# Rescheduled adaLN + 2:4 sparse FFN kernel: one-gather mixing weights with a vector transpose, a three-deep PSUM ring, early down projections, and an fp32 split tail for the last unit

A Trainium2 kernel in raw Bass, reviewed for correctness before it was run.

## The reference

~~~python
import numpy as np
import jax
import jax.numpy as jnp
def _softmax(x, axis=-1):
    return jax.nn.softmax(x, axis=axis)
def _gelu(x):
    return jax.nn.gelu(x, approximate=True)
def _silu(x):
    return jax.nn.silu(x)
def _sigmoid(x):
    return jax.nn.sigmoid(x)
def _layernorm(x, axis=-1, eps=1e-05):
    m = jnp.mean(x, axis=axis, keepdims=True)
    v = jnp.var(x, axis=axis, keepdims=True)
    return (x - m) / jnp.sqrt(v + eps)
def _scatter_add(tgt, idx, src, axis=0):
    return tgt.at[idx].add(src)
def _segment_sum(src, seg, n):
    return jax.ops.segment_sum(src, seg, n)
kernel_name = 'mk_adaln_ffn_d1_seqx_r8_c01dde'
def setup_inputs(seed: int=0):
    np.random.seed(seed)
    _w = jnp.asarray
    def _rec_inputs():
        import jax
        import jax.numpy as jnp
        _rk = jax.random.key(seed)
        x = -7.109e-05 + 0.9999 * jax.random.normal(jax.random.fold_in(_rk, 1), (32, 32, 256), jnp.float32)
        _lenS = 32 - jax.random.randint(jax.random.fold_in(_rk, 7), (32,), 0, max(1, 32 // 4) + 1, jnp.int32)
        _lenS2 = 32 - jax.random.randint(jax.random.fold_in(_rk, 8), (32,), 0, max(1, 32 // 4) + 1, jnp.int32)
        itok_B_1_198 = jax.random.randint(jax.random.fold_in(_rk, 11), (32,), 1, 199, jnp.int32)
        return (x, itok_B_1_198)
    x, itok_B_1_198 = _rec_inputs()
    def _L0_cond_setup():
        import jax, jax.numpy as jnp
        import numpy as np
        B, C, T = (128, 32, 256)
        S, D = (200, 32)
        key = jax.random.key(seed)
        k1, k2, k3 = jax.random.split(key, 3)
        x = jax.random.normal(k1, (B, C, T), dtype=jnp.float32)
        conditions = jax.random.randint(k2, (B,), 0, S, dtype=jnp.int64)
        weights = jax.random.normal(k3, (S, C, D), dtype=jnp.float32) / jnp.sqrt(jnp.float32(C))
        return {'x': x, 'conditions': conditions, 'weights': weights}
    _L0_cond_all = _L0_cond_setup()
    _L0_cond_in = {k: v for k, v in _L0_cond_all.items() if k in ('weights',)}
    del _L0_cond_all
    def _L0_ffn_setup():
        import jax, jax.numpy as jnp
        import numpy as np
        def _sparsify_2to4(h):
            B, S, I = h.shape
            g = h.reshape(B, S, I // 4, 4)
            a = jnp.abs(g)
            _, idx = jax.lax.top_k(a, 2)
            pos = jnp.arange(4)
            mask = (pos == idx[..., 0:1]) | (pos == idx[..., 1:2])
            return (g * mask.astype(g.dtype)).reshape(B, S, I)
        key = jax.random.key(seed)
        k1, k2, k3, k4 = jax.random.split(key, 4)
        B, S, H, I = (4, 256, 256, 1024)
        x = jax.random.normal(k1, (B, S, H), dtype=jnp.float32)
        w_gate = jax.random.normal(k2, (H, I), dtype=jnp.float32) / np.sqrt(H)
        w_up = jax.random.normal(k3, (H, I), dtype=jnp.float32) / np.sqrt(H)
        w_down = jax.random.normal(k4, (I, H), dtype=jnp.float32) / np.sqrt(I)
        return {'x': x, 'w_gate': w_gate, 'w_up': w_up, 'w_down': w_down}
    _L0_ffn_all = _L0_ffn_setup()
    _L0_ffn_in = {k: v for k, v in _L0_ffn_all.items() if k in ('w_gate', 'w_up', 'w_down')}
    del _L0_ffn_all
    return {'x': x, 'itok_B_1_198': itok_B_1_198, 'L0_cond_weights': _L0_cond_in['weights'], 'L0_ffn_w_gate': _L0_ffn_in['w_gate'], 'L0_ffn_w_up': _L0_ffn_in['w_up'], 'L0_ffn_w_down': _L0_ffn_in['w_down']}
def reference(x, itok_B_1_198, L0_cond_weights, L0_ffn_w_gate, L0_ffn_w_up, L0_ffn_w_down):
    import jax
    import jax.numpy as jnp
    def _L0_cond_ref(x, conditions, weights):
        import jax, jax.numpy as jnp
        import numpy as np
        B, C, T = (128, 32, 256)
        S, D = (200, 32)
        w = weights[conditions]
        return jnp.einsum('bct,bcd->bdt', x, w)
    def _L0_ffn_ref(x, w_gate, w_up, w_down):
        import jax, jax.numpy as jnp
        import numpy as np
        def _sparsify_2to4(h):
            B, S, I = h.shape
            g = h.reshape(B, S, I // 4, 4)
            a = jnp.abs(g)
            _, idx = jax.lax.top_k(a, 2)
            pos = jnp.arange(4)
            mask = (pos == idx[..., 0:1]) | (pos == idx[..., 1:2])
            return (g * mask.astype(g.dtype)).reshape(B, S, I)
        h = jax.nn.silu(jnp.einsum('bsh,hi->bsi', x, w_gate)) * jnp.einsum('bsh,hi->bsi', x, w_up)
        h_sparse = _sparsify_2to4(h)
        return jnp.einsum('bsi,ih->bsh', h_sparse, w_down)
    x = x + _L0_ffn_ref(_L0_cond_ref(x, itok_B_1_198, L0_cond_weights), L0_ffn_w_gate, L0_ffn_w_up, L0_ffn_w_down)
    return x
_drawn_inputs = setup_inputs
def setup_inputs(seed=0):
    import zlib
    import numpy as np
    out = dict(_drawn_inputs(seed))
    spreads = {}
    factors = {}
    for name, (base, spread) in spreads.items():
        noise = np.random.default_rng([zlib.crc32(name.encode()), seed]).standard_normal(out[name].shape)
        drawn = base * np.exp(spread * noise) if base else spread * noise
        out[name] = jnp.asarray(drawn.astype(out[name].dtype))
    for name, factor in factors.items():
        out[name] = (out[name] * factor).astype(out[name].dtype)
    return out
~~~

## The kernel before

This version passed the check below.

~~~python
import concourse.bass as bass
from concourse import mybir
from contextlib import ExitStack
def adaln_ffn(nc: bass.Bass, x: bass.AP, cond: bass.AP, cond_w: bass.AP, w_gate: bass.AP,
              w_up: bass.AP, w_down: bass.AP, out: bass.AP):
    f32 = mybir.dt.float32
    f32r = mybir.dt.float32r
    bf16 = mybir.dt.bfloat16
    i32 = mybir.dt.int32
    ALU = mybir.AluOpType
    ACT = mybir.ActivationFunctionType
    P = 128
    B, C, T = x.shape
    S, _, D = cond_w.shape
    I = w_gate.shape[1]
    NB = P // C
    NG = B // NB
    KT = T // P
    M = 4
    NQ = I // (M * P)
    NH = 2
    TH = B * D // NH
    GH = NG // NH
    UNITS = [(half, q) for half in range(NH) for q in range(NQ)]
    PAIRS = len(UNITS) * M
    RING = 4
    HI, LO = 0, 1
    x_v = x.rearrange("(g b) c t -> (b c) g t", b=NB)
    out_v = out.rearrange("(g b) c t -> (b c) g t", b=NB)
    gate_v = w_gate.rearrange("(k p) (q n) -> p k q n", p=P, q=NQ)
    up_v = w_up.rearrange("(k p) (q n) -> p k q n", p=P, q=NQ)
    down_v = w_down.rearrange("(q p j) h -> p q (j h)", q=NQ, j=M)
    table_v = cond_w.rearrange("s c d -> (s c) d")
    ctx = ExitStack()
    with ctx:
        def sb(name, shape, dt):
            return ctx.enter_context(nc.sbuf_tensor(name, shape, dt))
        def sem(name):
            return ctx.enter_context(nc.semaphore(name))
        x_sb = sb("x_sb", [P, NG, T], f32)
        cond_sb = sb("cond_sb", [P, B], i32)
        chan = sb("chan", [P, 1], f32)
        index = sb("index", [P, NG], i32)
        mix = sb("mix", [P, NG, D], f32)
        mix_diag = sb("mix_diag", [P, NG, NB, D], f32)
        raw_w = [sb("gate_raw", [P, NQ, KT, M * P], f32), sb("up_raw", [P, NQ, KT, M * P], f32)]
        down_raw = sb("down_raw", [P, NQ, M * T], f32)
        w_hl = [sb("gate_hl", [P, 2, NQ, KT, M, P], f32r), sb("up_hl", [P, 2, NQ, KT, M, P], f32r)]
        down_hl = sb("down_hl", [P, NQ, M, 2, T], f32r)
        y_hl = sb("y_hl", [P, 2, NH, KT, TH], f32r)
        silu = sb("silu", [P, 2, TH], f32)
        h = sb("h", [P, 2, M, TH], f32)
        a = sb("a", [P, M, TH], f32)
        wins = sb("wins", [P, 3, 2, TH], bf16)
        sums = sb("sums", [P, 2, 2, TH], bf16)
        count = sb("count", [P, 2, 2, TH], bf16)
        h_hl = sb("h_hl", [P, len(UNITS), 2, M, TH], f32r)
        bank = [ctx.enter_context(nc.psum_tensor(f"bank{i}", [P, TH], f32)) for i in range(2 * RING)]
        cond_in = sem("cond_in")
        x_in = [sem(f"x_in{i}") for i in range(NH)]
        w_in = [[sem(f"gate_in{q}") for q in range(NQ)], [sem(f"up_in{q}") for q in range(NQ)]]
        down_in = sem("down_in")
        chan_done = sem("chan_done")
        index_done = sem("index_done")
        mix_in = [sem(f"mix_in{g}") for g in range(NG)]
        zero_done = sem("zero_done")
        diag_done = sem("diag_done")
        mixed = sem("mixed")
        y_hi = sem("y_hi")
        y_lo = sem("y_lo")
        w_hi = sem("w_hi")
        w_lo = [sem(f"w_lo{q}") for q in range(NQ)]
        down_hi = sem("down_hi")
        down_lo = sem("down_lo")
        pair_done = sem("pair_done")
        silu_done = sem("silu_done")
        h_done = sem("h_done")
        abs_done = sem("abs_done")
        chain = sem("chain")
        masked = sem("masked")
        h_hi = sem("h_hi")
        h_lo = sem("h_lo")
        down_done = sem("down_done")
        out_done = sem("out_done")
        stored = sem("stored")
        block = ctx.enter_context(nc.Block())
        def gate_bank(n):
            return bank[2 * (n % RING)]
        def up_bank(n):
            return bank[2 * (n % RING) + 1]
        def y_bank(half, k):
            return bank[2 * (RING - 1) + k]
        def down_bank(g):
            return bank[g % (2 * RING)]
        W_ORDER = [(q, w) for q in range(NQ) for w in range(2)]
        @block.sync
        def _(sp):
            sp.dma_start(x_sb[:, 0:GH, :], x_v[:, 0:GH, :]).then_inc(x_in[0], 16)
            sp.dma_start(raw_w[1][:, 0], up_v[:, :, 0, :]).then_inc(w_in[1][0], 16)
            sp.dma_start(raw_w[0][:, 1], gate_v[:, :, 1, :]).then_inc(w_in[0][1], 16)
            sp.dma_start(x_sb[:, GH:NG, :], x_v[:, GH:NG, :]).then_inc(x_in[1], 16)
            sp.dma_start(down_raw[:], down_v).then_inc(down_in, 16)
            for g in range(NG):
                sp.wait_ge(out_done, g + 1)
                sp.dma_start(out_v[:, g, :], x_sb[:, g, :]).then_inc(stored, 16)
            sp.wait_ge(stored, 16 * NG)
        @block.gpsimd
        def _(pool):
            pool.iota(chan[:], pattern=[[0, 1]], base=0, channel_multiplier=1,
                      allow_small_or_imprecise_dtypes=True).then_inc(chan_done, 1)
            nc.gpsimd.memset(mix_diag[:], 0.0).then_inc(zero_done, 1)
            pool.wait_ge(index_done, 1)
            for g in range(NG):
                nc.gpsimd.indirect_dma_start(
                    out=mix[:, g, :], out_offset=None, in_=table_v,
                    in_offset=bass.IndirectOffsetOnAxis(ap=index[:, g:g + 1], axis=0),
                ).then_inc(mix_in[g], 16)
            for n, (q, w) in enumerate(W_ORDER):
                if q == 0:
                    continue
                pool.wait_ge(w_in[w][q], 16)
                pool.wait_ge(w_hi, n + 1)
                for k in range(KT):
                    last = nc.gpsimd.tensor_tensor(
                        w_hl[w][:, LO, q, k],
                        raw_w[w][:, q, k].rearrange("p (g j) -> p j g", j=M),
                        w_hl[w][:, HI, q, k].bitcast(f32), ALU.subtract)
                last.then_inc(w_lo[q], 1)
            for q in range(NQ):
                pool.wait_ge(down_hi, q + 1)
                nc.gpsimd.tensor_tensor(
                    down_hl[:, q, :, LO, :], down_raw[:, q].rearrange("p (j h) -> p j h", j=M),
                    down_hl[:, q, :, HI, :].bitcast(f32), ALU.subtract).then_inc(down_lo, 1)
        @block.scalar
        def _(act):
            act.dma_start(cond_sb[:], cond.partition_broadcast(P)).then_inc(cond_in, 16)
            act.dma_start(raw_w[0][:, 0], gate_v[:, :, 0, :]).then_inc(w_in[0][0], 16)
            act.dma_start(raw_w[1][:, 1], up_v[:, :, 1, :]).then_inc(w_in[1][1], 16)
            def high_weights(q, w):
                act.wait_ge(w_in[w][q], 16)
                for k in range(KT):
                    last = nc.scalar.activation(w_hl[w][:, HI, q, k],
                                                raw_w[w][:, q, k].rearrange("p (g j) -> p j g", j=M),
                                                ACT.Copy)
                last.then_inc(w_hi, 1)
            def high_y(half):
                for k in range(KT):
                    act.wait_ge(mixed, KT * half + k + 1)
                    nc.scalar.activation(y_hl[:, HI, half, k], y_bank(half, k)[:], ACT.Copy).then_inc(y_hi, 1)
            def high_down():
                act.wait_ge(down_in, 16)
                for q in range(NQ):
                    nc.scalar.activation(down_hl[:, q, :, HI, :],
                                         down_raw[:, q].rearrange("p (j h) -> p j h", j=M),
                                         ACT.Copy).then_inc(down_hi, 1)
            def gate_silu(n):
                act.wait_ge(pair_done, n + 1)
                if n >= 2:
                    act.wait_ge(h_done, n - 1)
                nc.scalar.activation(silu[:, n % 2], gate_bank(n)[:], ACT.Silu).then_inc(silu_done, 1)
            def absolute(u):
                act.wait_ge(h_done, M * (u + 1))
                if u >= 1:
                    act.wait_ge(masked, u)
                nc.scalar.activation(a[:], h[:, u % 2], ACT.Abs).then_inc(abs_done, 1)
            def high_h(u):
                act.wait_ge(masked, u + 1)
                nc.scalar.activation(h_hl[:, u, HI], h[:, u % 2], ACT.Copy).then_inc(h_hi, 1)
            high_weights(0, 0)
            high_y(0)
            high_weights(0, 1)
            high_weights(1, 0)
            high_weights(1, 1)
            high_y(1)
            for u in range(len(UNITS)):
                for j in range(M):
                    gate_silu(M * u + j)
                    if u >= 1 and j == M - 1:
                        high_h(u - 1)
                absolute(u)
                if u == 0:
                    high_down()
            high_h(len(UNITS) - 1)
        @block.vector
        def _(dve):
            steps = [0]
            def step(instruction):
                steps[0] += 1
                instruction.then_inc(chain, 1)
            def settle():
                dve.wait_ge(chain, steps[0])
            dve.wait_ge(chan_done, 1)
            dve.wait_ge(cond_in, 16)
            cond_v = cond_sb[:].rearrange("p (g b) -> p b g", b=NB)
            for b in range(NB):
                rows = slice(b * C, (b + 1) * C)
                step(nc.vector.tensor_scalar(index[rows, :], cond_v[rows, b, :], float(C), float(-b * C),
                                             ALU.mult, ALU.add))
            settle()
            nc.vector.tensor_scalar(index[:], index[:], chan[:], None, ALU.add).then_inc(index_done, 1)
            def diagonal(half):
                dve.wait_ge(zero_done, 1)
                tiles = slice(half * GH, (half + 1) * GH)
                for g in range(half * GH, (half + 1) * GH):
                    dve.wait_ge(mix_in[g], 16)
                for b in range(NB):
                    rows = slice(b * C, (b + 1) * C)
                    last = nc.vector.tensor_copy(mix_diag[rows, tiles, b, :], mix[rows, tiles, :])
                    last.then_inc(diag_done, 1)
            def low_weights(q, w):
                n = W_ORDER.index((q, w))
                dve.wait_ge(w_in[w][q], 16)
                dve.wait_ge(w_hi, n + 1)
                for k in range(KT):
                    last = nc.vector.tensor_tensor(
                        w_hl[w][:, LO, q, k],
                        raw_w[w][:, q, k].rearrange("p (g j) -> p j g", j=M),
                        w_hl[w][:, HI, q, k].bitcast(f32), ALU.subtract)
                last.then_inc(w_lo[q], 1)
            def low_y(half):
                for k in range(KT):
                    dve.wait_ge(mixed, KT * half + k + 1)
                    dve.wait_ge(y_hi, KT * half + k + 1)
                    nc.vector.tensor_tensor(y_hl[:, LO, half, k], y_bank(half, k)[:],
                                            y_hl[:, HI, half, k].bitcast(f32), ALU.subtract).then_inc(y_lo, 1)
            def product(n):
                u, j = divmod(n, M)
                if j == 0 and u >= 2:
                    dve.wait_ge(h_lo, u - 1)
                dve.wait_ge(silu_done, n + 1)
                nc.vector.tensor_tensor(h[:, u % 2, j], up_bank(n)[:], silu[:, n % 2],
                                        ALU.mult).then_inc(h_done, 1)
            def compare(u):
                dve.wait_ge(abs_done, u + 1)
                if u >= 1:
                    settle()
                step(nc.vector.tensor_tensor(wins[:, 0], a[:, 0:2], a[:, 2:4], ALU.is_ge))
                step(nc.vector.tensor_tensor(wins[:, 1], a[:, 0:2], a[:, 3:1:-1], ALU.is_ge))
                step(nc.vector.tensor_tensor(wins[:, 2], a[:, 0::2], a[:, 1::2], ALU.is_ge))
            def tally(u):
                settle()
                step(nc.vector.tensor_tensor(sums[:, 0], wins[:, 0], wins[:, 1], ALU.add))
                step(nc.vector.tensor_tensor(sums[:, 1], wins[:, 1], wins[:, 0, ::-1], ALU.add))
                settle()
                if u >= 1:
                    dve.wait_ge(masked, u)
                step(nc.vector.tensor_tensor(count[:, 0], sums[:, :, 0], wins[:, 2], ALU.add))
                step(nc.vector.tensor_tensor(count[:, 1], sums[:, :, 1], wins[:, 2], ALU.subtract))
            def mask(u):
                settle()
                hu = h[:, u % 2]
                for j, (cnt, op, bound) in enumerate([(count[:, 0, 0], ALU.is_ge, 2.0),
                                                      (count[:, 1, 0], ALU.is_ge, 1.0),
                                                      (count[:, 1, 1], ALU.is_le, 0.0),
                                                      (count[:, 0, 1], ALU.is_le, 1.0)]):
                    last = nc.vector.scalar_tensor_tensor(hu[:, j], cnt, bound, hu[:, j], op, ALU.mult)
                    if j < M - 1:
                        step(last)
                last.then_inc(masked, 1)
            def low_h(u):
                dve.wait_ge(masked, u + 1)
                dve.wait_ge(h_hi, u + 1)
                nc.vector.tensor_tensor(h_hl[:, u, LO], h[:, u % 2], h_hl[:, u, HI].bitcast(f32),
                                        ALU.subtract).then_inc(h_lo, 1)
            def output(g):
                dve.wait_ge(down_done, g + 1)
                step(nc.vector.tensor_tensor(x_sb[:, g, :], down_bank(g)[:, T:2 * T], x_sb[:, g, :], ALU.add))
                settle()
                nc.vector.tensor_tensor(x_sb[:, g, :], down_bank(g)[:, 0:T], x_sb[:, g, :],
                                        ALU.add).then_inc(out_done, 1)
            diagonal(0)
            low_weights(0, 0)
            low_y(0)
            low_weights(0, 1)
            diagonal(1)
            low_y(1)
            for u in range(len(UNITS) + 1):
                stages = [compare, tally, mask, low_h]
                for j in range(M):
                    if u < len(UNITS):
                        product(M * u + j)
                    if u >= 1:
                        stages[j](u - 1)
            for g in range(NG):
                output(g)
        @block.tensor
        def _(pe):
            def mixing(half):
                pe.wait_ge(x_in[half], 16)
                if half > 0:
                    pe.wait_ge(y_lo, KT * half)
                pe.wait_ge(diag_done, NB * (half + 1))
                for k in range(KT):
                    for i in range(GH):
                        g = half * GH + i
                        last = nc.tensor.matmul(y_bank(half, k)[:, i * P:(i + 1) * P],
                                                x_sb[:, g, k * P:(k + 1) * P],
                                                mix_diag[:, g].rearrange("p b d -> p (b d)"),
                                                start=True, stop=True)
                    last.then_inc(mixed, 1)
            def split_product(dst, stationary, moving):
                terms = [(HI, HI), (HI, LO), (LO, HI)]
                for k in range(KT):
                    for t, (s, m) in enumerate(terms):
                        last = nc.tensor.matmul(dst, stationary(s, k), moving(m, k),
                                                start=(k == 0 and t == 0), stop=(k == KT - 1 and t == 2))
                return last
            def gate_up(n):
                u, j = divmod(n, M)
                half, q = UNITS[u]
                if n >= RING:
                    pe.wait_ge(h_done, n - RING + 1)
                elif n == RING - 1:
                    pe.wait_ge(y_lo, KT * NH)
                if j == 0:
                    pe.wait_ge(y_lo, KT * (half + 1))
                for w, dst in ((0, gate_bank(n)), (1, up_bank(n))):
                    if n == 0 or (j == 0 and half == 0):
                        pe.wait_ge(w_lo[q], w + 1)
                        pe.wait_ge(w_hi, W_ORDER.index((q, w)) + 1)
                    last = split_product(dst[:], lambda s, k: w_hl[w][:, s, q, k, j],
                                         lambda m, k: y_hl[:, m, half, k])
                last.then_inc(pair_done, 1)
            def down(g, qs):
                half, i = divmod(g, GH)
                tokens = slice(i * P, (i + 1) * P)
                for q in qs:
                    u = half * NQ + q
                    pe.wait_ge(h_lo, u + 1)
                    for j in range(M):
                        first, end = q == 0 and j == 0, q == NQ - 1 and j == M - 1
                        nc.tensor.matmul(down_bank(g)[:], h_hl[:, u, HI, j, tokens],
                                         down_hl[:, q, j].rearrange("p s h -> p (s h)"),
                                         start=first, stop=end, skip_group_check=True)
                        last = nc.tensor.matmul(down_bank(g)[:, 0:T], h_hl[:, u, LO, j, tokens],
                                                down_hl[:, q, j, HI], start=False, stop=end,
                                                skip_group_check=True)
                if qs[-1] == NQ - 1:
                    last.then_inc(down_done, 1)
            mixing(0)
            for n in range(PAIRS):
                if n == 2:
                    mixing(1)
                gate_up(n)
            pe.wait_ge(down_lo, NQ)
            for g in range(GH):
                if g == 0:
                    pe.wait_ge(h_done, PAIRS - 2)
                down(g, range(NQ))
            pe.wait_ge(h_done, PAIRS)
            for q in range(NQ):
                for g in range(GH, NG):
                    down(g, [q])
_INS = ["x", "itok_B_1_198", "L0_cond_weights", "L0_ffn_w_gate", "L0_ffn_w_up", "L0_ffn_w_down"]
def kernel(**inputs):
    import numpy as _np
    import concourse.bacc as _bacc
    from concourse import mybir as _mybir
    from concourse.bass_utils import run_bass_kernel_spmd as _run
    nc = _bacc.Bacc("TRN2", target_bir_lowering=False, num_devices=1)
    arrays, args = {}, []
    for name in _INS:
        array = _np.ascontiguousarray(inputs[name])
        arrays[f"in_{name}"] = array
        args.append(nc.dram_tensor(f"in_{name}", array.shape, _mybir.dt.from_np(array.dtype),
                                   kind="ExternalInput").ap())
    out = nc.dram_tensor("out", inputs["x"].shape, _mybir.dt.float32, kind="ExternalOutput").ap()
    adaln_ffn(nc, *args, out)
    result = _run(nc, [arrays], core_ids=[0])
    return result.results[0]["out"]
~~~

## The change

The change shortens the start and the tail of the kernel. One indirect DMA fetches whole condition rows, a 32x32-block vector transpose turns them into the block-diagonal mixing operand, and scratch for both is borrowed from `h` and `a`. The gate/up ring shrinks to three bank pairs, so two banks serve mixing and then down projections that start before the gate/up work ends. The last unit skips its high/low split, uses fp32 matmuls and is masked in two token halves, while dummy matmuls warm the tensor engine.

~~~diff
--- before.py
+++ after.py
@@ -22,48 +22,53 @@
     TH = B * D // NH
     GH = NG // NH
     UNITS = [(half, q) for half in range(NH) for q in range(NQ)]
     PAIRS = len(UNITS) * M
-    RING = 4
+    RING = 3
+    BANKS = 8
+    WARM = 14
+    DOWN_AFTER = {11: [0], 13: [1], 15: [2, 3]}
+    LAST = len(UNITS) - 1
+    TB = TH // 2
     HI, LO = 0, 1
     x_v = x.rearrange("(g b) c t -> (b c) g t", b=NB)
     out_v = out.rearrange("(g b) c t -> (b c) g t", b=NB)
     gate_v = w_gate.rearrange("(k p) (q n) -> p k q n", p=P, q=NQ)
     up_v = w_up.rearrange("(k p) (q n) -> p k q n", p=P, q=NQ)
     down_v = w_down.rearrange("(q p j) h -> p q (j h)", q=NQ, j=M)
-    table_v = cond_w.rearrange("s c d -> (s c) d")
+    table_v = cond_w.rearrange("s c d -> s (c d)")
     ctx = ExitStack()
     with ctx:
         def sb(name, shape, dt):
             return ctx.enter_context(nc.sbuf_tensor(name, shape, dt))
         def sem(name):
             return ctx.enter_context(nc.semaphore(name))
         x_sb = sb("x_sb", [P, NG, T], f32)
-        cond_sb = sb("cond_sb", [P, B], i32)
-        chan = sb("chan", [P, 1], f32)
-        index = sb("index", [P, NG], i32)
-        mix = sb("mix", [P, NG, D], f32)
-        mix_diag = sb("mix_diag", [P, NG, NB, D], f32)
+        cond_sb = sb("cond_sb", [B, 1], i32)
         raw_w = [sb("gate_raw", [P, NQ, KT, M * P], f32), sb("up_raw", [P, NQ, KT, M * P], f32)]
         down_raw = sb("down_raw", [P, NQ, M * T], f32)
         w_hl = [sb("gate_hl", [P, 2, NQ, KT, M, P], f32r), sb("up_hl", [P, 2, NQ, KT, M, P], f32r)]
         down_hl = sb("down_hl", [P, NQ, M, 2, T], f32r)
         y_hl = sb("y_hl", [P, 2, NH, KT, TH], f32r)
-        silu = sb("silu", [P, 2, TH], f32)
+        warm = sb("warm", [P, TH], bf16)
+        silu = sb("silu", [P, 3, TH], f32)
         h = sb("h", [P, 2, M, TH], f32)
-        a = sb("a", [P, M, TH], f32)
+        a = sb("a", [P, 2, M, TH], f32)
+        mix_row = h[0:B, 1, 0:2].rearrange("b m t -> b (m t)")
+        mix_c = h[0:C, 1, 2:4].rearrange("c m t -> c (m t)").rearrange("c (d b) -> c d b", b=B)
+        mix_diag = a[:, 1, 0:2].rearrange("p m t -> p (m t)").rearrange(
+            "p (g b d) -> p g b d", g=NG, b=NB)
         wins = sb("wins", [P, 3, 2, TH], bf16)
         sums = sb("sums", [P, 2, 2, TH], bf16)
         count = sb("count", [P, 2, 2, TH], bf16)
-        h_hl = sb("h_hl", [P, len(UNITS), 2, M, TH], f32r)
-        bank = [ctx.enter_context(nc.psum_tensor(f"bank{i}", [P, TH], f32)) for i in range(2 * RING)]
+        h_hl = sb("h_hl", [P, LAST, 2, M, TH], f32r)
+        bank = [ctx.enter_context(nc.psum_tensor(f"bank{i}", [P, TH], f32)) for i in range(BANKS)]
         cond_in = sem("cond_in")
         x_in = [sem(f"x_in{i}") for i in range(NH)]
         w_in = [[sem(f"gate_in{q}") for q in range(NQ)], [sem(f"up_in{q}") for q in range(NQ)]]
         down_in = sem("down_in")
-        chan_done = sem("chan_done")
-        index_done = sem("index_done")
-        mix_in = [sem(f"mix_in{g}") for g in range(NG)]
+        gather_sent = sem("gather_sent")
+        mix_in = sem("mix_in")
         zero_done = sem("zero_done")
         diag_done = sem("diag_done")
         mixed = sem("mixed")
         y_hi = sem("y_hi")
@@ -81,41 +86,42 @@
         h_hi = sem("h_hi")
         h_lo = sem("h_lo")
         down_done = sem("down_done")
         out_done = sem("out_done")
+        warm_zero = sem("warm_zero")
         stored = sem("stored")
         block = ctx.enter_context(nc.Block())
         def gate_bank(n):
             return bank[2 * (n % RING)]
         def up_bank(n):
             return bank[2 * (n % RING) + 1]
-        def y_bank(half, k):
-            return bank[2 * (RING - 1) + k]
+        def y_bank(k):
+            return bank[2 * RING + k]
         def down_bank(g):
-            return bank[g % (2 * RING)]
+            return bank[2 * RING + g % 2] if g < GH + 2 else bank[2 * ((PAIRS - 3) % RING) + g % 2]
         W_ORDER = [(q, w) for q in range(NQ) for w in range(2)]
         @block.sync
         def _(sp):
+            sp.dma_start(cond_sb[:], cond.rearrange("(b one) -> b one", one=1)).then_inc(cond_in, 16)
             sp.dma_start(x_sb[:, 0:GH, :], x_v[:, 0:GH, :]).then_inc(x_in[0], 16)
-            sp.dma_start(raw_w[1][:, 0], up_v[:, :, 0, :]).then_inc(w_in[1][0], 16)
+            sp.wait_ge(gather_sent, 1)
             sp.dma_start(raw_w[0][:, 1], gate_v[:, :, 1, :]).then_inc(w_in[0][1], 16)
+            sp.dma_start(raw_w[1][:, 1], up_v[:, :, 1, :]).then_inc(w_in[1][1], 16)
             sp.dma_start(x_sb[:, GH:NG, :], x_v[:, GH:NG, :]).then_inc(x_in[1], 16)
             sp.dma_start(down_raw[:], down_v).then_inc(down_in, 16)
             for g in range(NG):
                 sp.wait_ge(out_done, g + 1)
                 sp.dma_start(out_v[:, g, :], x_sb[:, g, :]).then_inc(stored, 16)
             sp.wait_ge(stored, 16 * NG)
         @block.gpsimd
         def _(pool):
-            pool.iota(chan[:], pattern=[[0, 1]], base=0, channel_multiplier=1,
-                      allow_small_or_imprecise_dtypes=True).then_inc(chan_done, 1)
-            nc.gpsimd.memset(mix_diag[:], 0.0).then_inc(zero_done, 1)
-            pool.wait_ge(index_done, 1)
-            for g in range(NG):
-                nc.gpsimd.indirect_dma_start(
-                    out=mix[:, g, :], out_offset=None, in_=table_v,
-                    in_offset=bass.IndirectOffsetOnAxis(ap=index[:, g:g + 1], axis=0),
-                ).then_inc(mix_in[g], 16)
+            nc.gpsimd.memset(warm[:], 0.0).then_inc(warm_zero, 1)
+            pool.wait_ge(cond_in, 16)
+            nc.gpsimd.indirect_dma_start(
+                out=mix_row, out_offset=None, in_=table_v,
+                in_offset=bass.IndirectOffsetOnAxis(ap=cond_sb[:], axis=0),
+                engine_sem=gather_sent,
+            ).then_inc(mix_in, 16)
             for n, (q, w) in enumerate(W_ORDER):
                 if q == 0:
                     continue
                 pool.wait_ge(w_in[w][q], 16)
@@ -132,11 +138,11 @@
                     down_hl[:, q, :, LO, :], down_raw[:, q].rearrange("p (j h) -> p j h", j=M),
                     down_hl[:, q, :, HI, :].bitcast(f32), ALU.subtract).then_inc(down_lo, 1)
         @block.scalar
         def _(act):
-            act.dma_start(cond_sb[:], cond.partition_broadcast(P)).then_inc(cond_in, 16)
             act.dma_start(raw_w[0][:, 0], gate_v[:, :, 0, :]).then_inc(w_in[0][0], 16)
-            act.dma_start(raw_w[1][:, 1], up_v[:, :, 1, :]).then_inc(w_in[1][1], 16)
+            act.wait_ge(gather_sent, 1)
+            act.dma_start(raw_w[1][:, 0], up_v[:, :, 0, :]).then_inc(w_in[1][0], 16)
             def high_weights(q, w):
                 act.wait_ge(w_in[w][q], 16)
                 for k in range(KT):
                     last = nc.scalar.activation(w_hl[w][:, HI, q, k],
@@ -145,68 +151,64 @@
                 last.then_inc(w_hi, 1)
             def high_y(half):
                 for k in range(KT):
                     act.wait_ge(mixed, KT * half + k + 1)
-                    nc.scalar.activation(y_hl[:, HI, half, k], y_bank(half, k)[:], ACT.Copy).then_inc(y_hi, 1)
+                    nc.scalar.activation(y_hl[:, HI, half, k], y_bank(k)[:], ACT.Copy).then_inc(y_hi, 1)
             def high_down():
                 act.wait_ge(down_in, 16)
                 for q in range(NQ):
                     nc.scalar.activation(down_hl[:, q, :, HI, :],
                                          down_raw[:, q].rearrange("p (j h) -> p j h", j=M),
                                          ACT.Copy).then_inc(down_hi, 1)
             def gate_silu(n):
                 act.wait_ge(pair_done, n + 1)
-                if n >= 2:
-                    act.wait_ge(h_done, n - 1)
-                nc.scalar.activation(silu[:, n % 2], gate_bank(n)[:], ACT.Silu).then_inc(silu_done, 1)
-            def absolute(u):
-                act.wait_ge(h_done, M * (u + 1))
-                if u >= 1:
-                    act.wait_ge(masked, u)
-                nc.scalar.activation(a[:], h[:, u % 2], ACT.Abs).then_inc(abs_done, 1)
+                if n >= 3:
+                    act.wait_ge(h_done, n - 2)
+                nc.scalar.activation(silu[:, n % 3], gate_bank(n)[:], ACT.Silu).then_inc(silu_done, 1)
+            def absolute(n):
+                u, j = divmod(n, M)
+                act.wait_ge(h_done, n + 1)
+                if j == 0 and u >= 2:
+                    act.wait_ge(masked, u - 1)
+                nc.scalar.activation(a[:, u % 2, j], h[:, u % 2, j], ACT.Abs).then_inc(abs_done, 1)
             def high_h(u):
                 act.wait_ge(masked, u + 1)
                 nc.scalar.activation(h_hl[:, u, HI], h[:, u % 2], ACT.Copy).then_inc(h_hi, 1)
             high_weights(0, 0)
             high_y(0)
             high_weights(0, 1)
-            high_weights(1, 0)
-            high_weights(1, 1)
-            high_y(1)
-            for u in range(len(UNITS)):
-                for j in range(M):
-                    gate_silu(M * u + j)
-                    if u >= 1 and j == M - 1:
-                        high_h(u - 1)
-                absolute(u)
-                if u == 0:
+            for n in range(PAIRS):
+                u, j = divmod(n, M)
+                gate_silu(n)
+                if n >= 1:
+                    absolute(n - 1)
+                if n == 0:
+                    high_weights(1, 0)
+                    high_y(1)
+                elif n == 1:
+                    high_weights(1, 1)
+                elif n == 4:
                     high_down()
-            high_h(len(UNITS) - 1)
+                if u >= 1 and j == M - 1:
+                    high_h(u - 1)
+            absolute(PAIRS - 1)
         @block.vector
         def _(dve):
             steps = [0]
             def step(instruction):
                 steps[0] += 1
                 instruction.then_inc(chain, 1)
             def settle():
                 dve.wait_ge(chain, steps[0])
-            dve.wait_ge(chan_done, 1)
-            dve.wait_ge(cond_in, 16)
-            cond_v = cond_sb[:].rearrange("p (g b) -> p b g", b=NB)
-            for b in range(NB):
-                rows = slice(b * C, (b + 1) * C)
-                step(nc.vector.tensor_scalar(index[rows, :], cond_v[rows, b, :], float(C), float(-b * C),
-                                             ALU.mult, ALU.add))
-            settle()
-            nc.vector.tensor_scalar(index[:], index[:], chan[:], None, ALU.add).then_inc(index_done, 1)
-            def diagonal(half):
+            def diagonal():
+                nc.vector.memset(mix_diag, 0.0).then_inc(zero_done, 1)
+                dve.wait_ge(mix_in, 16)
+                step(nc.vector.transpose(mix_c, mix_row.rearrange("b (c d) -> b d c", c=C)))
+                settle()
                 dve.wait_ge(zero_done, 1)
-                tiles = slice(half * GH, (half + 1) * GH)
-                for g in range(half * GH, (half + 1) * GH):
-                    dve.wait_ge(mix_in[g], 16)
                 for b in range(NB):
-                    rows = slice(b * C, (b + 1) * C)
-                    last = nc.vector.tensor_copy(mix_diag[rows, tiles, b, :], mix[rows, tiles, :])
+                    last = nc.vector.tensor_copy(mix_diag[b * C:(b + 1) * C, :, b, :],
+                                                 mix_c[:, :, b::NB].rearrange("c d g -> c g d"))
                     last.then_inc(diag_done, 1)
             def low_weights(q, w):
                 n = W_ORDER.index((q, w))
                 dve.wait_ge(w_in[w][q], 16)
@@ -220,41 +222,41 @@
             def low_y(half):
                 for k in range(KT):
                     dve.wait_ge(mixed, KT * half + k + 1)
                     dve.wait_ge(y_hi, KT * half + k + 1)
-                    nc.vector.tensor_tensor(y_hl[:, LO, half, k], y_bank(half, k)[:],
+                    nc.vector.tensor_tensor(y_hl[:, LO, half, k], y_bank(k)[:],
                                             y_hl[:, HI, half, k].bitcast(f32), ALU.subtract).then_inc(y_lo, 1)
             def product(n):
                 u, j = divmod(n, M)
                 if j == 0 and u >= 2:
                     dve.wait_ge(h_lo, u - 1)
                 dve.wait_ge(silu_done, n + 1)
-                nc.vector.tensor_tensor(h[:, u % 2, j], up_bank(n)[:], silu[:, n % 2],
+                nc.vector.tensor_tensor(h[:, u % 2, j], up_bank(n)[:], silu[:, n % 3],
                                         ALU.mult).then_inc(h_done, 1)
-            def compare(u):
-                dve.wait_ge(abs_done, u + 1)
+            def compare(u, t):
+                dve.wait_ge(abs_done, M * (u + 1))
                 if u >= 1:
                     settle()
-                step(nc.vector.tensor_tensor(wins[:, 0], a[:, 0:2], a[:, 2:4], ALU.is_ge))
-                step(nc.vector.tensor_tensor(wins[:, 1], a[:, 0:2], a[:, 3:1:-1], ALU.is_ge))
-                step(nc.vector.tensor_tensor(wins[:, 2], a[:, 0::2], a[:, 1::2], ALU.is_ge))
-            def tally(u):
-                settle()
-                step(nc.vector.tensor_tensor(sums[:, 0], wins[:, 0], wins[:, 1], ALU.add))
-                step(nc.vector.tensor_tensor(sums[:, 1], wins[:, 1], wins[:, 0, ::-1], ALU.add))
+                au = a[:, u % 2, :, t]
+                step(nc.vector.tensor_tensor(wins[:, 0, :, t], au[:, 0:2], au[:, 2:4], ALU.is_ge))
+                step(nc.vector.tensor_tensor(wins[:, 1, :, t], au[:, 0:2], au[:, 3:1:-1], ALU.is_ge))
+                step(nc.vector.tensor_tensor(wins[:, 2, :, t], au[:, 0::2], au[:, 1::2], ALU.is_ge))
+            def tally(u, t):
+                settle()
+                step(nc.vector.tensor_tensor(sums[:, 0, :, t], wins[:, 0, :, t], wins[:, 1, :, t], ALU.add))
+                step(nc.vector.tensor_tensor(sums[:, 1, :, t], wins[:, 1, :, t], wins[:, 0, ::-1, t], ALU.add))
                 settle()
                 if u >= 1:
                     dve.wait_ge(masked, u)
-                step(nc.vector.tensor_tensor(count[:, 0], sums[:, :, 0], wins[:, 2], ALU.add))
-                step(nc.vector.tensor_tensor(count[:, 1], sums[:, :, 1], wins[:, 2], ALU.subtract))
-            def mask(u):
-                settle()
-                hu = h[:, u % 2]
-                for j, (cnt, op, bound) in enumerate([(count[:, 0, 0], ALU.is_ge, 2.0),
-                                                      (count[:, 1, 0], ALU.is_ge, 1.0),
-                                                      (count[:, 1, 1], ALU.is_le, 0.0),
-                                                      (count[:, 0, 1], ALU.is_le, 1.0)]):
-                    last = nc.vector.scalar_tensor_tensor(hu[:, j], cnt, bound, hu[:, j], op, ALU.mult)
+                step(nc.vector.tensor_tensor(count[:, 0, :, t], sums[:, :, 0, t], wins[:, 2, :, t], ALU.add))
+                step(nc.vector.tensor_tensor(count[:, 1, :, t], sums[:, :, 1, t], wins[:, 2, :, t], ALU.subtract))
+            def mask(u, t):
+                settle()
+                for j, (which, op, bound) in enumerate([((0, 0), ALU.is_ge, 2.0), ((1, 0), ALU.is_ge, 1.0),
+                                                        ((1, 1), ALU.is_le, 0.0), ((0, 1), ALU.is_le, 1.0)]):
+                    hj = h[:, u % 2, j, t]
+                    last = nc.vector.scalar_tensor_tensor(hj, count[:, which[0], which[1], t], bound, hj,
+                                                          op, ALU.mult)
                     if j < M - 1:
                         step(last)
                 last.then_inc(masked, 1)
             def low_h(u):
@@ -267,34 +269,46 @@
                 step(nc.vector.tensor_tensor(x_sb[:, g, :], down_bank(g)[:, T:2 * T], x_sb[:, g, :], ALU.add))
                 settle()
                 nc.vector.tensor_tensor(x_sb[:, g, :], down_bank(g)[:, 0:T], x_sb[:, g, :],
                                         ALU.add).then_inc(out_done, 1)
-            diagonal(0)
             low_weights(0, 0)
+            diagonal()
             low_y(0)
             low_weights(0, 1)
-            diagonal(1)
-            low_y(1)
-            for u in range(len(UNITS) + 1):
-                stages = [compare, tally, mask, low_h]
-                for j in range(M):
-                    if u < len(UNITS):
-                        product(M * u + j)
-                    if u >= 1:
-                        stages[j](u - 1)
-            for g in range(NG):
+            whole = slice(0, TH)
+            for n in range(PAIRS):
+                u, j = divmod(n, M)
+                product(n)
+                if n == 1:
+                    low_y(1)
+                if n == PAIRS - 1:
+                    output(0)
+                    output(1)
+                if u >= 1:
+                    [compare, tally, mask, lambda u, t: low_h(u)][j](u - 1, whole)
+            for t in range(0, TH, TB):
+                for stage in (compare, tally, mask):
+                    stage(LAST, slice(t, t + TB))
+                if t == 0:
+                    output(2)
+                    output(3)
+            for g in range(GH, NG):
                 output(g)
         @block.tensor
         def _(pe):
+            def warm_up():
+                pe.wait_ge(warm_zero, 1)
+                for _ in range(WARM):
+                    nc.tensor.matmul(bank[0][:], warm[:, 0:P], warm[:], start=True, stop=True)
             def mixing(half):
                 pe.wait_ge(x_in[half], 16)
                 if half > 0:
                     pe.wait_ge(y_lo, KT * half)
-                pe.wait_ge(diag_done, NB * (half + 1))
+                pe.wait_ge(diag_done, NB)
                 for k in range(KT):
                     for i in range(GH):
                         g = half * GH + i
-                        last = nc.tensor.matmul(y_bank(half, k)[:, i * P:(i + 1) * P],
+                        last = nc.tensor.matmul(y_bank(k)[:, i * P:(i + 1) * P],
                                                 x_sb[:, g, k * P:(k + 1) * P],
                                                 mix_diag[:, g].rearrange("p b d -> p (b d)"),
                                                 start=True, stop=True)
                     last.then_inc(mixed, 1)
@@ -309,10 +323,8 @@
                 u, j = divmod(n, M)
                 half, q = UNITS[u]
                 if n >= RING:
                     pe.wait_ge(h_done, n - RING + 1)
-                elif n == RING - 1:
-                    pe.wait_ge(y_lo, KT * NH)
                 if j == 0:
                     pe.wait_ge(y_lo, KT * (half + 1))
                 for w, dst in ((0, gate_bank(n)), (1, up_bank(n))):
                     if n == 0 or (j == 0 and half == 0):
@@ -325,32 +337,46 @@
                 half, i = divmod(g, GH)
                 tokens = slice(i * P, (i + 1) * P)
                 for q in qs:
                     u = half * NQ + q
-                    pe.wait_ge(h_lo, u + 1)
+                    if u < LAST:
+                        pe.wait_ge(h_lo, u + 1)
+                    else:
+                        pe.wait_ge(masked, LAST + i * P // TB + 1)
                     for j in range(M):
                         first, end = q == 0 and j == 0, q == NQ - 1 and j == M - 1
+                        if u == LAST:
+                            last = nc.tensor.matmul(down_bank(g)[:, 0:T], h[:, u % 2, j, tokens],
+                                                    down_raw[:, q, j * T:(j + 1) * T], start=False, stop=end,
+                                                    skip_group_check=True)
+                            continue
                         nc.tensor.matmul(down_bank(g)[:], h_hl[:, u, HI, j, tokens],
                                          down_hl[:, q, j].rearrange("p s h -> p (s h)"),
                                          start=first, stop=end, skip_group_check=True)
                         last = nc.tensor.matmul(down_bank(g)[:, 0:T], h_hl[:, u, LO, j, tokens],
                                                 down_hl[:, q, j, HI], start=False, stop=end,
                                                 skip_group_check=True)
                 if qs[-1] == NQ - 1:
                     last.then_inc(down_done, 1)
+            warm_up()
             mixing(0)
             for n in range(PAIRS):
-                if n == 2:
+                if n == 1:
                     mixing(1)
                 gate_up(n)
-            pe.wait_ge(down_lo, NQ)
-            for g in range(GH):
-                if g == 0:
-                    pe.wait_ge(h_done, PAIRS - 2)
-                down(g, range(NQ))
-            pe.wait_ge(h_done, PAIRS)
+                for g in DOWN_AFTER.get(n, []):
+                    if g == 0:
+                        pe.wait_ge(down_lo, NQ)
+                        pe.wait_ge(y_lo, KT * NH)
+                    elif g >= 2:
+                        pe.wait_ge(out_done, g - 1)
+                    down(g, range(NQ))
             for q in range(NQ):
                 for g in range(GH, NG):
+                    if q == 0 and g < GH + 2:
+                        pe.wait_ge(out_done, g - 1)
+                    elif q == 0:
+                        pe.wait_ge(h_done, PAIRS - 2)
                     down(g, [q])
 _INS = ["x", "itok_B_1_198", "L0_cond_weights", "L0_ffn_w_gate", "L0_ffn_w_up", "L0_ffn_w_down"]
 def kernel(**inputs):
     import numpy as _np
~~~

## The check

The check is the build for the chip, then a run in the instruction-level simulator with its race detector on. The run must end, and the outputs must be finite and agree with the reference within bounds. The ways it can end:

A. it passes
B. a data race: two accesses to the same memory (SBUF, PSUM or DRAM) that nothing orders, a PSUM bank conflict among them
C. a semaphore race: a wait that different increments can meet, or an increment or clear that is not ordered with a wait and can change what the wait sees
D. deadlock or hang: instructions wait on each other for ever, whether the build finds the cycle, the simulator stops, or the run times out
E. NaN or inf turns up in an output or on the way
F. wrong values: finite, but they differ from the reference by more than the check allows
G. a read of memory that was never written or still holds another tile's data, or an access out of bounds
H. the build refuses the kernel: no space, an operand or instruction that the hardware rules do not allow, or a check of the builder such as low-precision accumulation
I. the chip stops the program with an error

## The review, before the run

Sizes: NG=8, GH=4, KT=2, M=4, NQ=2, TH=512, PAIRS=16, LAST=3, TB=256.

**Borrowed scratch (highest risk).**
- `mix_row` and `mix_c` are disjoint parts of `h[0:32, 1]`. Both are first overwritten by `product(4)` to `product(7)`. The transpose is settled on `chain`. The copies increment `diag_done`, PE waits for it, and DVE waits on `mixed` in `low_y(0)`. The reuse is ordered.
- `mix_diag` is `a[:, 1, 0:2]`, overwritten by `absolute(4)` and `absolute(5)`. ACT has already passed `mixed` >= 4 in `high_y(1)` at n=0, so both mixings have finished reading.
- The memset covers all 1024 columns on 128 partitions, and `zero_done` is waited on before the copies. No NaN remains.

**Layout.** The transpose input is (b; d, c) and the output (c; d, b), one 32x32 block per d, so `mix_c[c,d,b] = w[cond[b]][c,d]`. `b::NB` selects batches g*4+b, matching `x_v`. All three axes are 32, so shapes agree. The cross-partition copies start at 0 and write at 0/32/64/96.

**PSUM banks.**
- The ring uses banks 0–5. PE waits `h_done` >= n-2, which covers `product(n-3)` and the silu before it.
- Banks 6 and 7 serve mixing, then g=0..5. `mixing(1)` waits `y_lo` >= 2 and `down(0)` waits `y_lo` >= 4. g=2,3,4,5 wait `out_done` >= 1,2,3,4, each the previous user of that bank.
- g=6,7 use banks 2 and 3, last used by pair 13. `h_done` >= 14 covers both readers.
- Warm-up writes bank 0 before pair 0 on the same engine, and nobody reads it.

**Counts.**
- `masked` reaches 3 after units 0–2, then 4 and 5 for the two halves. PE waits 4 for i=0,1 and 5 for i=2,3.
- `abs_done` ends at 16; `compare` waits `M * (u + 1)`.
- `silu` has three slots and waits `h_done` >= n-2.
- `h_lo` reaches 3, and `h_hl` has three units. The last unit never indexes it.
- `down_done` rises in order g=0..7. `w_hi` still follows `W_ORDER`.

**Deadlock.**
- `down(0)` after pair 11 needs `low_h(1)`, which DVE runs after `product(11)`. That needs only pair 11 and ACT's `high_h(1)`.
- `output(0)` and `output(1)` at n=15 need downs already issued after pairs 11 and 13.
- `down(2)` and `down(3)` need only those outputs.
- `high_y(1)` on ACT precedes `gate_silu(1)`, but PE runs `mixing(1)` before `gate_up(1)`. No cycle appears.

**Vector-engine ordering.**
- `compare` settles before rewriting `wins`, and `tally` waits `masked` before rewriting `count`.
- In the second half of the last unit the `count`, `sums`, `wins` and `h` slices are disjoint from the first half.
- PE reads h rows for all j after one `masked` increment, relying on in-order DVE completion. `high_h` already did this in the passing version.

**Last unit.** h row p, slot j meets `down_raw` row q*512+4p+j, as `down_v` lays out. fp32 loses nothing against the split. `down_in` reaches PE through `down_hi` and `down_lo`. Columns T:2T hold only the q=0 correction for half 1, which is right. They never see `stop=True`, but `skip_group_check=True` is given, and the Trainium skill's PSUM page says last_mm has no observable effect.

**Space.** About 201,700 bytes per partition against roughly 212,992 usable. All eight PSUM banks are used, as before.

**Least trust.** The gather and transpose calls: `engine_sem=gather_sent` must exist and add at least 1, or SP and ACT stop. `nc.vector.transpose` must accept a three-dimensional strided fp32 operand and treat it as a stream of blocks. The Trainium skill's VectorE page describes independent 32x32 block transposes, which fits. Nothing in the code contradicts either use.

Chances: A 83%, B 4%, C 1%, D 2%, E 1%, F 3%, G 1%, H 4%, I 1%.

Forecast: A

## The result

The version passed the check.

## An earlier try

An earlier version of this change deadlocked:

~~~text
DeadlockException: Deadlock detected!
simulate(): machine quiescent with 6 timeline(s) still parked — deadlock:
  core 0 I-200: parked on SemWait { wait: SyncWait { sync_type: semaphore, id: 120, ant_name: Some("pair_done"), wait_mode: sem_ge_imm, wait_value: Some(16), wait_reg: None }, receive_overhead_ns: 4 }
  core 0 I-327: parked on SemWait { wait: SyncWait { sync_type: semaphore, id: 121, ant_name: Some("silu_done"), wait_mode: sem_ge_imm, wait_value: Some(16), wait_reg: None }, receive_overhead_ns: 7 }
  core 0 I-329: parked on DeviceAcquire { device: Engine { engine: DVE, component: WAIT_STAGE }, role: OTHER, parts: DeviceParts { mask: 65535, mode: 0 } }
  core 0 I-60: parked on SemWait { wait: SyncWait { sync_type: semaphore, id: 129, ant_name: Some("out_done"), wait_mode: sem_ge_imm, wait_value: Some(1), wait_reg: None }, receive_overhead_ns: 0 }
  core 0 I-678: parked on SemWait { wait: SyncWait { sync_type: semaphore, id: 129, ant_name: Some("out_done"), wait_mode: sem_ge_imm, wait_value: Some(1), wait_reg: None }, receive_overhead_ns: 12 }
[cut]
~~~

From that version to this one:

~~~diff
--- before.py
+++ after.py
@@ -26,7 +26,7 @@
     RING = 3
     BANKS = 8
     WARM = 14
-    DOWN_AFTER = {11: [0], 13: [1], 14: [2], 15: [3]}
+    DOWN_AFTER = {11: [0], 13: [1], 15: [2, 3]}
     LAST = len(UNITS) - 1
     TB = TH // 2
     HI, LO = 0, 1
@@ -280,15 +280,18 @@
                 product(n)
                 if n == 1:
                     low_y(1)
+                if n == PAIRS - 1:
+                    output(0)
+                    output(1)
                 if u >= 1:
                     [compare, tally, mask, lambda u, t: low_h(u)][j](u - 1, whole)
             for t in range(0, TH, TB):
                 for stage in (compare, tally, mask):
                     stage(LAST, slice(t, t + TB))
                 if t == 0:
-                    output(0)
-                    output(1)
-            for g in range(2, NG):
+                    output(2)
+                    output(3)
+            for g in range(GH, NG):
                 output(g)
         @block.tensor
         def _(pe):
~~~

## Why

**The order of projections and outputs.** This is the place the earlier try decides. `down(2)` reuses bank 6 after `down(0)`, so PE first runs `pe.wait_ge(out_done, g - 1)`, here `out_done` >= 1. Only `output(0)` on DVE can give that first increment.

In the earlier version the table had `14: [2]`. In code order PE ran `gate_up(14)`, then `down(2)`, then `gate_up(15)`. DVE ran `product(15)` and only later `output(0)`. PE therefore held `out_done` >= 1 in front of `gate_up(15)`, `pair_done` stayed at 15, ACT waited for 16 in `gate_silu(15)`, and DVE waited for `silu_done` 16 in `product(15)`, ahead of the awaited `output(0)`. The log shows these waits: `pair_done` at 16, `silu_done` at 16, and two timelines on `out_done` at 1. From the code those two are the first store on SP and `down(2)` on PE.

This version has `DOWN_AFTER = {11: [0], 13: [1], 15: [2, 3]}`. PE issues `gate_up(15)` before it waits on any output, so the chain from PE through ACT to DVE drains. `down(0)` and `down(1)`, which come earlier, wait on no output.

`output(0)` and `output(1)` also moved up to n = 15, but still behind `product(15)`. By the code that move alone would have left the cycle in place, and moving `down(2)` alone would have broken it. Neither half was run separately.

The later part follows the same order. `output(2)` and `output(3)` come after outputs 0 and 1 on DVE. `down(4)` and `down(5)` wait for `out_done` 3 and 4.

**Banks 6 and 7.** Mixing, then g = 0 to 5, share them. For g = 2 to 5 the `out_done` waits separate each projection from the reader two before it. Dropping the one for g = 2 would let a `start=True` matmul write bank 6 while `output(0)` may still read it (not run). `pe.wait_ge(y_lo, KT * NH)` is less critical: `gate_up(8)` has already waited for `y_lo` 4.

**The last unit.** PE reads masked `h` directly. `masked` stands at 3 after units 0 to 2, then reaches 4 and 5 for the two token halves. `pe.wait_ge(masked, LAST + i * P // TB + 1)` gives 4 for i = 0, 1 and 5 for i = 2, 3. A wait of 4 for every group would allow reads of tokens not yet masked (not run).

**Borrowed scratch.** `mix_diag` lies in `a[:, 1, 0:2]`. ACT passes `mixed` 4 in `high_y(1)` at n = 0, well before `absolute(4)` writes there. `mix_row` and `mix_c` lie in `h[:, 1]`. The settled transpose and `low_y(0)`, which needs mixing and hence `diag_done`, come before `product(4)` on DVE.

**Other rings.** `silu` slot n % 3 was last read by `product(n-3)`, and ACT waits for `h_done` n - 2. `a` alternates by unit, and ACT waits for `masked` u - 1 before unit u reuses a half.

**Numbers.** The last unit multiplies fp32 `h` by `down_raw`, so it needs no low-part term. Columns T:2T hold only the q = 0 correction for half 1, and `output` adds it.

The passing check covers the gather, the `engine_sem` increment and the transpose layout together. The evidence does not show how much numerical margin remains, which of the two edits was needed by experiment, or what any single wait contributes.

## On a chip

No chip run is shown. The warm-up matmuls aim at the PE clock gate, which the Trainium skill's page "TensorE: Matmul & The Clock Gate" describes as set by PE activity over a free-running window of about 3.4 µs, so whether 14 of them pay off on silicon is open. That the banks, waits and transpose behave there as in the simulator rests on the code alone.

## The review in hindsight

The forecast was right. The deciding step is the deadlock paragraph: "`output(0)` and `output(1)` at n=15 need downs already issued after pairs 11 and 13", followed by "`down(2)` and `down(3)` need only those outputs." Together they place the outputs and their producers correctly.

There is one real gap. The second sentence stops short: those outputs sit behind `product(15)`, which needs `gate_up(15)`, so `down(2)` must come after `gate_up(15)` on PE. The review never states that condition, and it is exactly what the earlier try violated. Setting the table entry `15: [2, 3]` beside `if n == PAIRS - 1:` would have shown it.

The bank, `masked` and scratch counts were correct. The doubt about `engine_sem` and `nc.vector.transpose` was fair, and the run settled it for the build and the simulator.

## What to carry to other kernels

When consumer work is moved earlier in an in-order engine's stream, take every wait it brings along and find the increment that satisfies it. Then follow that increment's own prerequisites back to the moved engine: if any of them is issued after the moved wait, the program deadlocks. Here one projection placed a single trip too early closed such a cycle across three compute engines, and by the code placing it after the last producer opened it.
